# A change to a kernel

A Trainium2 kernel in raw Bass. Each change is traced through the code before it is run; then its result is given, and at the end why.

## The inputs

From the reference program:

~~~python
kernel_name = 'mk_cond_seq_d4_seqx_r2_28f49e'
~~~

The reference program's inputs, by name, type and shape:

~~~text
x: float32 [8, 512, 512]
cond_2048: float32 [8, 1024]
cond_1024: float32 [8, 512]
mask_BxS_ik0: int32 [8, 512]
mask_BxSx1_fk1: float32 [8, 512, 1]
mask_BxS_ff1: float32 [8, 512]
L0_cond_norm_scale: float32 [512]
L0_cond_norm_bias: float32 [512]
L0_cond_Wq: float32 [512, 512]
L0_cond_bq: float32 [512]
L0_cond_Wk: float32 [512, 512]
L0_cond_bk: float32 [512]
L0_cond_Wv: float32 [512, 512]
L0_cond_bv: float32 [512]
L0_cond_film_emb_W: float32 [1024, 1024]
L0_cond_film_emb_b: float32 [1024]
L0_cond_film_norm_scale: float32 [512]
L0_cond_film_norm_bias: float32 [512]
L0_cond_film_out_W: float32 [512, 512]
L0_cond_film_out_b: float32 [512]
L1_cond_ln_w: float32 [512]
L1_cond_ln_b: float32 [512]
L1_cond_Wq: float32 [512, 512]
L1_cond_bq: float32 [512]
L1_cond_Wk: float32 [512, 512]
L1_cond_bk: float32 [512]
L1_cond_Wv: float32 [512, 512]
L1_cond_bv: float32 [512]
L1_cond_W_emb: float32 [1024, 1024]
L1_cond_b_emb: float32 [1024]
L1_cond_ln2_w: float32 [512]
L1_cond_ln2_b: float32 [512]
L1_cond_W_out: float32 [512, 512]
L1_cond_b_out: float32 [512]
L2_cond_norm_w: float32 [512]
L2_cond_norm_b: float32 [512]
L2_cond_q_w: float32 [512, 512]
L2_cond_q_b: float32 [512]
L2_cond_k_w: float32 [512, 512]
L2_cond_k_b: float32 [512]
L2_cond_v_w: float32 [512, 512]
L2_cond_v_b: float32 [512]
L2_cond_emb_w: float32 [1024, 1024]
L2_cond_emb_b: float32 [1024]
L2_cond_sb_norm_w: float32 [512]
L2_cond_sb_norm_b: float32 [512]
L2_cond_out_w: float32 [512, 512]
L2_cond_out_b: float32 [512]
L3_cond_norm1_g: float32 [512]
L3_cond_norm1_b: float32 [512]
L3_cond_norm2_g: float32 [512]
L3_cond_norm2_b: float32 [512]
L3_cond_Wx: float32 [1024, 512]
L3_cond_bx: float32 [1024]
L3_cond_Wz: float32 [1024, 512]
L3_cond_bz: float32 [1024]
L3_cond_Wf: float32 [512, 1024]
L3_cond_bf: float32 [512]
L3_cond_Wada: float32 [1536, 1024]
L3_cond_bada: float32 [1536]
L3_cond_Wc1: float32 [1024, 1024]
L3_cond_bc1: float32 [1024]
L3_cond_Wc2: float32 [1024, 1024]
L3_cond_bc2: float32 [1024]
L3_cond_Wdbc1: float32 [96, 1024]
L3_cond_Wdt1: float32 [1024, 64]
L3_cond_bdt1: float32 [1024]
L3_cond_Alog1: float32 [1024, 16]
L3_cond_Dp1: float32 [1024]
L3_cond_Wdbc2: float32 [96, 1024]
L3_cond_Wdt2: float32 [1024, 64]
L3_cond_bdt2: float32 [1024]
L3_cond_Alog2: float32 [1024, 16]
L3_cond_Dp2: float32 [1024]
~~~

## The kernel

This version passes the check below. Parts that the changes do not touch are left out, as marked.

~~~python
import concourse.bass as bass
from concourse import mybir
from contextlib import ExitStack
F32 = mybir.dt.float32
I32 = mybir.dt.int32
ALU = mybir.AluOpType
ACT = mybir.ActivationFunctionType
AX = mybir.AxisListType
P = 128
B = 8
T = 512
D = 512
# ... lines 13 to 15 left out
TT = T // P
DT = D // P
ET = E // P
# ... lines 19 to 22 left out
G2, B2, BX, BC, BZ, BDT, DPC = 0, 4, 8, 16, 32, 40, 56
# ... lines 24 to 35 left out
        at = self.first[name] + k
# ... lines 37 to 39 left out
        at = self.first[name] + k - ring
# ... lines 41 to 47 left out
    at = [i[0] for i in plan].index(first)
# ... lines 49 to 51 left out
    before = (b + 1) * count(plan) + count(plan[:at])
# ... lines 53 to 67 left out
        sb = lambda n, s, t=F32: ctx.enter_context(nc.sbuf_tensor("pro_" + n, s, t))
        sem = lambda n: sems.take("pro_" + n)
        cond = sb("cond", [B, E])
        ident = sb("ident", [P, P])
        silu_t = sb("silu_t", [P, ET, B])
        w_mod = [sb(f"w_mod{i}", [P, ET, 512]) for i in range(2)]
        cols = sb("cols", [P, 3, 8 * DT])
# ... lines 75 to 163 left out
                def turn(i):
                    pe.wait_ge(fused_ready, i + 1)
                    if i >= 2:
                        pe.wait_ge(tile_ready, i - 1)
                    for k in range(DT):
                        last = pe.transpose(banks[6 + i % 2][:, k * P:(k + 1) * P],
                                            wz_all[i // ET][:, i % ET, k * P:(k + 1) * P], ident[:, :])
                    last.then_inc(tile_full, 1)
# ... lines 172 to 267 left out
                dve.tensor_tensor(mod_all["bzc"][:, :], banks[5][:, 0:16], mod_all["ssm_cols"][:, BC:BC + 16], ALU.add
                                  ).then_inc(bzc_ready, 1)
# ... lines 270 to 275 left out
def attention_layer(nc, sems, d, mod_all, banks, layer, x_in, x_out):
# ... lines 277 to 291 left out
    HG = 4
    NG = H // HG
    UNITS = TT * H
    with ExitStack() as ctx:
        sb = lambda n, s, t=F32: ctx.enter_context(nc.sbuf_tensor(pre + n, s, t))
        sem = lambda n: sems.take(pre + n)
        w = [sb(f"w{i}", [P, DT, D]) for i in range(4)]
        cols = sb("cols", [P, 8 * DT])
        rows = sb("rows", [P, 3, D])
        ident = sb("ident", [P, P])
# ... lines 302 to 347 left out
        q_sum_ready, v_ready, out_ready = sem("q_sum_ready"), sem("v_ready"), sem("out_ready")
# ... lines 349 to 390 left out
        def attention_pe(pe, b):
            pe.wait_ge(*wait_drained(b - 1, "Q", DT - 1))
            pe.wait_ge(*wait_drained(b - 1, "O", TT - 1))
            def scores(g):
                quad, t = g // TT, g % TT
# ... lines 396 to 432 left out
        def attention_act(act, b):
            def exps(g):
                for i in range(HG):
# ... lines 436 to 438 left out
                    act.activation(prob[:, u % (2 * HG), :], prob[:, u % (2 * HG), :], ACT.Exp, scale=-1.0,
                                   bias=s_max[:, u:u + 1],
# ... lines 441 to 481 left out
        with nc.Block() as block:
# ... lines 483 to 546 left out
            def _(act):
# ... lines 548 to 569 left out
                def body(b, pair, j, last):
# ... lines 571 to 583 left out
                    for k in range(DT):
                        drain(b, "TY", k, h_t[:, k, :], ACT.Silu,
                              scale=mod_all["gain"][:, layer, k, bass.ds(b, 1)],
                              bias=mod_all["shift"][:, layer, k, bass.ds(b, 1)])
# ... lines 588 to 802 left out
def softmax_layer(nc, sems, d, mod_all, banks, x_in, x_out):
    layer, H = 2, 16
    dh = D // H
    HG = 4
    GROUPS = (H // HG) * TT
# ... lines 808 to 811 left out
    order = [(name, 0, k) for name in ("T", "K", "Q", "V") for k in range(4)]
    start, slots = len(order), {}
    for b in range(B):
        around = [("YT", b - 1), ("T", b + 1), ("K", b + 1), ("TY", b - 1), ("Q", b + 1), ("O", b - 1), ("V", b + 1)]
        mine = [(name, c, k) for name, c in around for k in range(4)]
        for i, part in enumerate(mine):
            if 0 <= part[1] < B:
                at = 2 + i * 2 * (GROUPS - 1) // len(mine)
# ... lines 820 to 828 left out
    with ExitStack() as ctx:
        sb = lambda n, s: ctx.enter_context(nc.sbuf_tensor("l2_" + n, s, F32))
        sem = lambda n: sems.take("l2_" + n)
        two = range(2)
        w = [sb(f"w{i}", [P, DT, D]) for i in range(4)]
        cols = sb("cols", [P, 8 * DT])
        rows = sb("rows", [P, 2, D])
        ident = sb("ident", [P, P])
# ... lines 837 to 871 left out
        y_rstd_ready, yn_ready, q_sum_ready, out_ready = sem("y_rstd"), sem("yn"), sem("q_sum"), sem("out_ready")
# ... lines 873 to 875 left out
        with nc.Block() as block:
# ... lines 877 to 942 left out
            def _(act):
                act.wait_ge(const_loaded, 4 * 16)
                col = lambda v, k: cols[:, v * DT + k:v * DT + k + 1]
                def drain(name, b, k):
# ... lines 947 to 955 left out
                    else:
                        ins = act.activation(h_t[:, k, :], f_bank, ACT.Silu, scale=mod_all["gain"][:, layer, k, b:b + 1],
                                             bias=mod_all["shift"][:, layer, k, b:b + 1])
                    ins.then_inc(drained["act"], 1)
                def exps(step, i):
# ... lines 961 to 964 left out
                    act.activation(prob[:, u % (2 * HG), :], prob[:, u % (2 * HG), :], ACT.Exp, scale=-1.0,
                                   bias=s_max[:, u % (2 * HG):u % (2 * HG) + 1],
                                   accum_out=q_sum[b % 2][:, g % TT, h:h + 1]).then_inc(p_ready, 1)
                def turned(step, i):
# ... lines 969 to 995 left out
            def _(pe):
                pe.wait_ge(const_loaded, 4 * 16)
                wq, wk, wv, wo = w
                def filler(name, b, k):
                    at = place[name, b, k]
# ... lines 1001 to 1033 left out
                def scores(step):
                    b, g = step // GROUPS, step % GROUPS
                    quad, t = g // TT, g % TT
# ... lines 1037 to 1045 left out
                def turn(step, i):
                    u = step * HG + i
                    pe.wait_ge(p_ready, u + 1)
                    if i >= 2:
                        pe.wait_ge(pt_ready[0], step * 2 + i - 1)
                    elif step >= 1:
                        pe.wait_ge(pt_ready[1], step * 2 - 1 + i)
                    for m in range(TT):
                        last = pe.transpose(t_banks[u % 2][:, m * P:(m + 1) * P],
                                            prob[:, u % (2 * HG), m * P:(m + 1) * P], ident[:, :])
                    last.then_inc(pt_full, 1)
                def values(step):
                    b, g = step // GROUPS, step % GROUPS
                    quad, t = g // TT, g % TT
# ... lines 1060 to 1096 left out
            def _(dve):
# ... lines 1098 to 1164 left out
                def turned(step, i):
# ... lines 1166 to 1170 left out
                def y_copy(quad):
# ... lines 1172 to 1174 left out
                    dve.tensor_copy(y_t[:, quad % DT, :], v_bank).then_inc(y_drained, 1)
# ... lines 1176 to 1178 left out
                for part in order[:start]:
                    drain(*part)
                for i in range(HG):
                    maxima(0, i)
                for step in range(STEPS):
# ... lines 1184 to 1196 left out
                    for part in slots.get((step, 0), []):
                        drain(*part)
# ... lines 1199 to 1210 left out
                    for part in slots.get((step, 1), []):
                        drain(*part)
# ... lines 1213 to 1220 left out
def front_layer(nc, sems, d, mod_all, banks, x_in):
    with ExitStack() as ctx:
        sb = lambda n, s: ctx.enter_context(nc.sbuf_tensor("fr_" + n, s, F32))
        sem = lambda n: sems.take("fr_" + n)
        two = range(2)
        ident = sb("ident", [P, P])
# ... lines 1227 to 1238 left out
        mx = sb("mx", [P, ET, T])
# ... lines 1240 to 1247 left out
        cols = mod_all["ssm_cols"]
        const_loaded, half_ready, wx_loaded = sem("const_loaded"), sem("half_ready"), sem("wx_loaded")
        x_loaded, ada_loaded = [sem(f"x_loaded{j}") for j in two], [sem(f"ada_loaded{j}") for j in two]
        stats_ready, mv_ready, var_ready, rstd_ready = sem("stats"), sem("mv"), sem("var"), sem("rstd")
        stats2_ready, mv2_ready, var2_ready, rstd2_ready = sem("stats2"), sem("mv2"), sem("var2"), sem("rstd2")
        norm_ready, scale_ready, xs_ready, xn_ready = sem("norm"), sem("scale"), sem("xs"), sem("xn")
# ... lines 1254 to 1258 left out
        with nc.Block() as block:
            @block.sync
            def _(sp):
# ... lines 1262 to 1267 left out
                sp.dma_start(ident[:, :], d["ident"]).then_inc(const_loaded, 16)
# ... lines 1269 to 1277 left out
                for b in range(B):
# ... lines 1279 to 1293 left out
                    for h in range(2):
                        sp.wait_ge(mx_ready, b * ET + h * 4 + 4)
                        sp.dma_start(d["mx_d"][b, h * 4:(h + 1) * 4].rearrange("m p t -> p m t"),
                                     mx[:, h * 4:(h + 1) * 4, :]).then_inc(mx_stored, 16)
# ... lines 1298 to 1303 left out
            def _(pool):
                pool.memset(minus_half[:, :], -0.5).then_inc(half_ready, 1)
                pool.wait_ge(half_ready, 1)
                def rsqrt(b, agg, out, agg_sem, var_sem, out_sem):
                    pool.wait_ge(agg_sem, (b + 1) * TT)
                    pool.tensor_scalar(out[:, :], agg[:, :, 1], EPS, 0.0, ALU.add, ALU.add).then_inc(var_sem, 1)
# ... lines 1310 to 1331 left out
            def _(act):
                act.wait_ge(const_loaded, 6 * 16)
                for b in range(B):
                    for k in range(DT):
# ... lines 1336 to 1338 left out
                        act.activation(xn_t[b % 2][:, k, :], banks[k % 2], ACT.Identity, scale=cols[:, G2 + k:G2 + k + 1],
                                       bias=cols[:, B2 + k:B2 + k + 1]).then_inc(t_drained, 1)
# ... lines 1341 to 1386 left out
            def _(dve):
                def drains(b):
                    if b == 0:
                        dve.wait_ge(const_loaded, 6 * 16)
                    for s in range(2):
# ... lines 1392 to 1394 left out
                        dve.tensor_scalar(dbc[s][:, :], banks[2 + s][0:R + N, :], c_bias[:, s:s + 1], None, ALU.add
# ... lines 1396 to 1399 left out
                    dve.tensor_tensor(b_tm[:, :, :, :], banks[4][:, 0:TT * 32].rearrange("p (t s n) -> p t s n", t=TT, s=2),
                                      b_bias[:, :, R + N:R + 2 * N].unsqueeze(1).broadcast_to([P, TT, 2, N]), ALU.add
                                      ).then_inc(b_drained, 1)
                for b in range(B):
# ... lines 1404 to 1414 left out
                    for t in range(TT):
                        dve.tensor_scalar(xs[j][:, t, :], x[j][:, t, :], mv[:, t, 0:1], rstd[:, t:t + 1],
                                          ALU.subtract, ALU.mult).then_inc(norm_ready, 1)
                    for t in range(TT):
                        dve.wait_ge(norm_ready, b * TT + t + 1)
                        dve.tensor_tensor(xs[j][:, t, :], xs[j][:, t, :], ada[j][:, 0, :], ALU.mult
                                          ).then_inc(scale_ready, 1)
                    for t in range(TT):
                        dve.wait_ge(scale_ready, b * TT + t + 1)
                        dve.tensor_tensor(xs[j][:, t, :], xs[j][:, t, :], ada[j][:, 1, :], ALU.add
# ... lines 1425 to 1436 left out
                    for t in range(TT):
                        dve.tensor_scalar(xn[j][:, t, :], xs[j][:, t, :], mv2[:, t, 0:1], rstd2[:, t:t + 1],
                                          ALU.subtract, ALU.mult).then_inc(xn_ready, 1)
                drains(B - 1)
def scan_layer(nc, sems, d, mod_all, wide, x_out):
    SLOTS = B * 2 * ET
    CHUNKS = SLOTS * 8
    QUADS = SLOTS * 4
    DECAYS, STATES, ROWS, WZ = 6, 4, 5, 3
    AHEAD = DECAYS // 2
    CAP = 15.0
    where = lambda slot: (slot // 16, slot // 8 % 2, slot % 8)
    with ExitStack() as ctx:
        sb = lambda n, s: ctx.enter_context(nc.sbuf_tensor("sc_" + n, s, F32))
        sem = lambda n: sems.take("sc_" + n)
        two = range(2)
        ident = sb("ident", [P, P])
        half = sb("half", [P, 64])
        wdt = sb("wdt", [P, 2, ET // 2, P])
        neg_a = sb("neg_a", [P, 2, ET, N])
        w_out = sb("w_out", [P, ET, D])
        cap = sb("cap", [P, 1])
        cap_bias = sb("cap_bias", [P, 2 * ET])
        dp_bias = sb("dp_bias", [P, ET])
        dp_part = sb("dp_part", [P, 2 * ET])
        xn_t = sb("xn_t", [P, DT, T])
        w_z = [sb(f"w_z{i}", [P, DT, P]) for i in range(WZ)]
        dlt = [sb(f"dlt{i}", [P, T]) for i in two]
        b_tm = [sb(f"b_tm{i}", [P, 4, N]) for i in two]
        diag = sb("diag", [P, 8, 4, 64, 2])
        c_rows = [sb(f"c_rows{i}", [P, 4, T]) for i in range(ROWS)]
        soft = sb("soft", [P, T])
        delta = [sb(f"delta{i}", [P, T]) for i in two]
        du = sb("du", [P, T])
# ... lines 1471 to 1478 stand in the diff
        gate = sb("gate", [P, D])
        cols, bzc = mod_all["ssm_cols"], mod_all["bzc"]
        dbu = wide[0:2]
        acc = [wide[2][:, 0:512], wide[2][:, 512:1024]]
        z_bank, s_bank = wide[3][:, 0:512], wide[3][:, 512:1024]
        const_loaded, const_ready, cap_ready = sem("const_loaded"), sem("const_ready"), sem("cap_ready")
        cols_ready = sem("cols_ready")
        w_out_loaded, xn_loaded = sem("w_out_loaded"), sem("xn_loaded")
        w_z_loaded = [sem(f"w_z_loaded{i}") for i in range(WZ)]
        dlt_loaded, b_loaded = [sem(f"dlt_loaded{i}") for i in two], [sem(f"b_loaded{i}") for i in two]
        c_loaded = [sem(f"c_loaded{i}") for i in range(ROWS)]
        mx_loaded, resid_loaded = [sem(f"mx_loaded{i}") for i in two], [sem(f"resid_loaded{i}") for i in two]
        gate_loaded, out_stored = sem("gate_loaded"), [sem(f"out_stored{i}") for i in two]
        diag_ready, dl_full, soft_ready, delta_ready = sem("diag_ready"), sem("dl_full"), sem("soft_ready"), sem("delta_ready")
# ... lines 1493 to 1500 stand in the diff
                sp.dma_start(ident[:, :], d["ident"]).then_inc(const_loaded, 16)
                sp.dma_start(half[:, :], d["half_ident"]).then_inc(const_loaded, 16)
                sp.dma_start(wdt[:, :, :, :].rearrange("p s i n -> p (s i n)"), d["wdt"]).then_inc(const_loaded, 16)
                sp.dma_start(neg_a[:, :, :, :].rearrange("p s k n -> p (s k n)"), d["alog"]).then_inc(const_loaded, 16)
# ... lines 1505 to 1511 left out
                def load_c(quad):
                    r, q = quad // 4, quad % 4
                    sp.dma_start(c_rows[quad % ROWS][:, :, :].rearrange("p n t -> p (n t)"),
                                 d["c_d"][r // 2, r % 2].rearrange("n t -> (n t)").unsqueeze(0)
                                 [:, q * 4 * T:(q + 1) * 4 * T].broadcast_to([P, 4 * T])
                                 ).then_inc(c_loaded[quad % ROWS], 16)
                def load_w(slot):
                    b, s, m = where(slot)
# ... lines 1520 to 1523 left out
                def load_resid(b, t):
                    at = b * TT + t
                    sp.dma_start(resid[t % 2][:, :], d["resid_d"][b, t * P:(t + 1) * P, :]).then_inc(resid_loaded[t % 2], 16)
                def store(b, t):
                    sp.wait_ge(out_ready, b * TT + t + 1)
                    sp.dma_start(x_out[b, t * P:(t + 1) * P, :], resid[t % 2][:, :]).then_inc(out_stored[t % 2], 16)
                def load_gate(b):
                    sp.dma_start(gate[:, :], d["ada_d"][b:b + 1, 2 * D:3 * D].broadcast_to([P, D])
                                 ).then_inc(gate_loaded, 16)
# ... lines 1533 to 1535 left out
                for quad in range(4):
                    load_c(quad)
                load_w(1)
                load_w(2)
                sp.dma_start(w_out[:, :, :], d["wfT"].rearrange("(k p) n -> p k n", p=P)).then_inc(w_out_loaded, 16)
                for slot in range(SLOTS):
                    b, s, m = where(slot)
# ... lines 1543 to 1551 left out
                    if slot + WZ < SLOTS:
                        sp.wait_ge(z_full, slot + 1)
                        load_w(slot + WZ)
                    if s == 1:
                        at = b * ET + m
                        if at >= 2:
                            sp.wait_ge(gated_ready, at - 1)
                        sp.dma_start(mx[m % 2][:, :], d["mx_d"][b, m]).then_inc(mx_loaded[m % 2], 16)
# ... lines 1560 to 1573 stand in the diff
                    if m == 7 and r + 1 < 2 * B:
# ... lines 1575 to 1581 stand in the diff
                    load_resid(B - 1, t)
                for t in range(TT):
                    store(B - 1, t)
# ... lines 1585 to 1590 left out
            def _(pool):
                pool.memset(cap[:, :], CAP).then_inc(cap_ready, 1)
                pool.wait_ge(const_loaded, 4 * 16)
                def build(r, c):
                    if c == 0:
                        pool.wait_ge(b_loaded[r % 2], (r // 2 + 1) * 32)
                    if r >= 1:
                        pool.wait_ge(dbu_full, 4 * (64 * (r - 1) + 56 + c + 1))
                    pool.tensor_tensor(diag[:, c, :, :, :],
                                       b_tm[r % 2][:, :, 2 * c:2 * c + 2].unsqueeze(2).broadcast_to([P, 4, 64, 2]),
                                       half[:, :].unsqueeze(1).unsqueeze(3).broadcast_to([P, 4, 64, 2]), ALU.mult
# ... lines 1602 to 1615 stand in the diff
                for c in range(8):
                    build(0, c)
                for quad in range(QUADS):
                    slot, q = quad // 4, quad % 4
                    b, s, m = where(slot)
                    r = slot // 8
                    pool.wait_ge(scanned, 4 * (quad + 1))
# ... lines 1623 to 1625 left out
                    pool.tensor_tensor(state[quad % STATES][:, :, :], state[quad % STATES][:, :, :],
                                       c_rows[(r * 4 + q) % ROWS][:, :, :], ALU.mult).then_inc(weighted, 1)
                    if m == 7 and r + 1 < 2 * B:
                        build(r + 1, 2 * q)
# ... lines 1630 to 1637 stand in the diff
            @block.scalar
            def _(act):
                act.wait_ge(const_loaded, 4 * 16)
                flat = neg_a[:, :, :, :].rearrange("p s k n -> p (s k n)")
                act.preload_act_table_set("natural_log_exp_and_others")
                act.activation(flat, flat, ACT.Exp).then_inc(const_ready, 1)
                act.wait_ge(const_ready, 1)
                act.activation(flat, flat, ACT.Copy, scale=-1.0).then_inc(const_ready, 1)
                act.wait_ge(const_ready, 2)
                act.wait_ge(cols_ready, 2)
                act.wait_ge(cap_ready, 1)
                def softplus(slot):
                    b, s, m = where(slot)
                    i = s * ET + m
                    act.wait_ge(dl_full, 2 * (slot + 1))
                    if slot >= 1:
                        act.wait_ge(delta_ready, slot)
                    act.activation(soft[:, :], s_bank, ACT.Relu, scale=-1.0, bias=cap_bias[:, i:i + 1]
                                   ).then_inc(soft_ready, 1)
                    act.wait_ge(soft_ready, 3 * slot + 1)
                    act.activation(soft[:, :], soft[:, :], ACT.Exp, scale=-1.0, bias=cap[:, :]).then_inc(soft_ready, 1)
                def softplus_end(slot):
                    act.wait_ge(soft_ready, 3 * slot + 2)
                    act.activation(soft[:, :], soft[:, :], ACT.Ln, bias=1.0).then_inc(soft_ready, 1)
                def direct(slot):
# ... lines 1663 to 1671 stand in the diff
                    if slot >= 2:
                        act.wait_ge(dbu_full, 4 * 8 * (slot - 1))
                    act.activation(du_t[slot % 2][:, :, :].rearrange("p k n -> p (k n)"), s_bank, ACT.Copy
# ... lines 1675 to 1697 stand in the diff
                        if chunk % 8 == 0:
                            act.wait_ge(delta_ready, slot + 1)
                        for i in range(2):
                            step = chunk * 2 + i
                            n = step % N
                            if step >= DECAYS:
                                act.wait_ge(scanned, step - DECAYS + 1)
                            act.activation(decay[step % DECAYS][:, :], delta[slot % 2][:, :], ACT.Exp,
                                           scale=neg_a[:, s, m, n:n + 1]).then_inc(decay_ready, 1)
# ... lines 1707 to 1718 stand in the diff
                def dt_product(slot):
                    b, s, m = where(slot)
                    r, i = slot // 8, m % 2
                    if m == 0:
                        pe.wait_ge(dlt_loaded[r % 2], (r // 2 + 1) * 32)
                    if slot >= 1:
                        pe.wait_ge(du_t_ready, slot)
                    for g in range(2):
                        half_of = slice(g * 64, (g + 1) * 64)
                        pe.matmul(s_bank[half_of, :], wdt[i * R:(i + 1) * R, s, m // 2, half_of],
                                  dlt[r % 2][i * R:(i + 1) * R, :], start=True, stop=True).then_inc(dl_full, 1)
                def z_product(slot, ks):
                    b, s, m = where(slot)
                    if 0 in ks:
                        pe.wait_ge(w_z_loaded[slot % WZ], (slot // WZ + 1) * 16)
                        if s == 0 and m == 0:
                            pe.wait_ge(xn_loaded, (b + 1) * 16)
# ... lines 1736 to 1751 stand in the diff
                def inputs(chunk):
                    slot, c = chunk // 8, chunk % 8
                    r = slot // 8
                    if c == 0:
                        pe.wait_ge(du_t_ready, slot + 1)
                    if slot % 8 == 0:
                        pe.wait_ge(diag_ready, r * 8 + c + 1)
                    if chunk >= 2:
                        pe.wait_ge(scanned, 2 * (chunk - 1))
                    for k in range(4):
                        for i in range(2):
                            rows = slice(i * 64, (i + 1) * 64)
                            to = dbu[chunk % 2][:, i * 512:(i + 1) * 512].rearrange("p (j k n) -> p k j n", k=4, n=2)
                            for g in range(2):
                                cols_to = slice(g * 64, (g + 1) * 64)
                                last = pe.matmul(to[cols_to, k, :, :], du_t[slot % 2][rows, k, cols_to],
                                                 diag[rows, c, k, :, :], start=True, stop=True)
                                if k == 3:
                                    last.then_inc(dbu_full, 1)
                def sums(quad, h):
                    slot, q = quad // 4, quad % 4
# ... lines 1773 to 1780 stand in the diff
                            to = (g + i) % 2
                            ins = pe.matmul(acc[i][to * 64:(to + 1) * 64, :], half[g * 64:(g + 1) * 64, :],
                                            state[quad % STATES][g * 64:(g + 1) * 64, n, :],
                                            start=(q == 0 and h == 0), stop=(q == 3 and h == 1))
                            if h == 1:
# ... lines 1786 to 1805 stand in the diff
                        continue
                    slot, c = chunk // 8, chunk % 8
                    b, s, m = where(slot)
                    if c <= 3 and slot >= 1:
# ... lines 1810 to 1833 stand in the diff
                dve.wait_ge(const_loaded, 4 * 16)
                dve.tensor_scalar(cap_bias[:, :], cols[:, BDT:BDT + 2 * ET], -1.0, CAP, ALU.mult, ALU.add)
                dve.tensor_tensor(dp_part[:, :], bzc[:, :], cols[:, DPC:DPC + 2 * ET], ALU.mult).then_inc(cols_ready, 1)
                dve.wait_ge(cols_ready, 1)
                dve.tensor_tensor(dp_bias[:, :], dp_part[:, 0:ET], dp_part[:, ET:2 * ET], ALU.add
                                  ).then_inc(cols_ready, 1)
                def step_size(slot):
                    b, s, m = where(slot)
                    i = s * ET + m
                    dve.wait_ge(soft_ready, 3 * (slot + 1))
                    dve.scalar_tensor_tensor(delta[slot % 2][:, :], s_bank, cols[:, BDT + i:BDT + i + 1], soft[:, :],
                                             ALU.add, ALU.max).then_inc(delta_ready, 1)
                def scaled_input(slot):
                    b, s, m = where(slot)
                    i = s * ET + m
                    dve.wait_ge(z_full, slot + 1)
                    dve.wait_ge(delta_ready, slot + 1)
                    if slot >= 1:
                        dve.wait_ge(turned, slot)
# ... lines 1853 to 1909 stand in the diff
                    output(B - 1, piece)
def program(nc, d, out):
    with ExitStack() as ctx:
        wide = [ctx.enter_context(nc.psum_tensor(f"wide{i}", [P, 1024], F32)) for i in range(4)]
        banks = [wide[i // 2][:, (i % 2) * 512:(i % 2 + 1) * 512] for i in range(8)]
        sb = lambda n, s: ctx.enter_context(nc.sbuf_tensor(n, s, F32))
        mod_all = {"gain": sb("gain", [P, 3, DT, B]), "shift": sb("shift", [P, 3, DT, B]),
                   "ssm_cols": sb("ssm_cols", [P, 72]), "bzc": sb("bzc", [P, 16])}
# ... lines 1918 to 1941 left out
def kernel(**inputs):
# ... lines 1943 to 1958 left out
    arrays = {
        "x": v["x"],
        "cond": v["cond_2048"],
        "ident": np.eye(P, dtype=np.float32),
# ... lines 1963 to 1977 left out
        "wdt": np.stack([s("Wdt1").T, s("Wdt2").T]).reshape(2, R, ET // 2, 2, P).transpose(3, 1, 0, 2, 4).reshape(P, -1),
# ... lines 1979 to 1998 left out
~~~

## The check

Each version is built for the chip and then run in the instruction-level simulator with its race detector on. The run must end, and the outputs must be finite and agree with the reference within bounds. A version can fail by a data race, a semaphore race, a deadlock, NaN or inf, wrong values, a read of memory that it has not written, or a refusal by the build. The simulator fills memory that was never written with NaN and refuses most reads of bytes that still belong to an earlier tile.

## Change 1, to the kernel above

~~~diff
--- before.py
+++ after.py
@@ -1471,8 +1471,9 @@
         du_t = [sb(f"du_t{i}", [P, 4, P]) for i in two]
         decay = [sb(f"decay{i}", [P, T]) for i in range(DECAYS)]
         state = [sb(f"state{i}", [P, 4, T]) for i in range(STATES)]
-        y_sum = sb("y_sum", [P, ET, T])
-        gated = sb("gated", [P, ET, T])
+        y_sum = [sb(f"y_sum{i}", [P, ET, T]) for i in two]
+        swap = sb("swap", [P, T])
+        o_part = sb("o_part", [P, 256])
         mx = [sb(f"mx{i}", [P, T]) for i in two]
         resid = [sb(f"resid{i}", [P, D]) for i in two]
         o_gated = sb("o_gated", [P, D])
@@ -1493,8 +1494,9 @@
         z_full, z_direct, du_ready, turned, du_t_ready = sem("z_full"), sem("z_direct"), sem("du_ready"), sem("turned"), sem("du_t_ready")
         decay_ready, dbu_full, scanned = sem("decay_ready"), sem("dbu_full"), sem("scanned")
         weighted, summed, swapped = sem("weighted"), sem("summed"), sem("swapped")
-        y_added, gated_ready = sem("y_added"), sem("gated_ready")
-        o_full, o_drained, out_ready = sem("o_full"), sem("o_drained"), sem("out_ready")
+        acc_drained, y_added, gated_ready = sem("acc_drained"), sem("y_added"), sem("gated_ready")
+        o_full, o_halved, o_drained = sem("o_full"), sem("o_halved"), sem("o_drained")
+        o_scaled, out_ready = sem("o_scaled"), sem("out_ready")
         with nc.Block() as block:
             @block.sync
             def _(sp):
@@ -1560,14 +1562,17 @@
                     if s == 1 and m == 6 and b + 1 < B:
                         sp.wait_ge(z_full, 16 * (b + 1))
                         load_xn(b + 1)
-                    if b >= 1:
-                        o, at = b - 1, slot % 16
-                        if at == 0:
+                    for o, at in ((b - 1, slot % 16), (b - 2, slot % 16 + 16)):
+                        if o < 0 or o == B - 1:
+                            continue
+                        if at in (6, 10, 14, 18):
+                            store(o, at // 4 - 1)
+                        if at == 3:
+                            if o >= 1:
+                                sp.wait_ge(out_ready, o * TT)
                             load_gate(o)
-                        if at in (4, 6, 8, 10):
-                            store(o, at // 2 - 2)
-                        if at in (0, 2, 4, 6):
-                            t = at // 2
+                        if at in (2, 6, 10, 14):
+                            t = at // 4
                             if o * TT + t >= 2:
                                 sp.wait_ge(out_stored[t % 2], (o * 2 + t // 2) * 16)
                             load_resid(o, t)
@@ -1575,7 +1580,8 @@
                         for q in range(1, 4):
                             sp.wait_ge(weighted, 4 * slot + q)
                             load_c(4 * (r + 1) + q)
-                sp.wait_ge(o_drained, (B - 1) * 2 * TT)
+                store(B - 2, TT - 1)
+                sp.wait_ge(out_ready, (B - 1) * TT)
                 load_gate(B - 1)
                 for t in range(2):
                     sp.wait_ge(out_stored[t], (B - 1) * 32)
@@ -1602,14 +1608,16 @@
                                        ).then_inc(diag_ready, 1)
                 def gating(slot):
                     b, s, m = where(slot)
-                    pool.wait_ge(y_added, 2 * (slot + 1))
+                    pool.wait_ge(y_added, slot + 1)
                     pool.wait_ge(mx_loaded[m % 2], (b * 4 + m // 2 + 1) * 16)
-                    if m == 0 and b >= 1:
-                        pool.wait_ge(o_full, b * 2 * TT)
-                    pool.tensor_tensor(gated[:, m, :], y_sum[:, m, :], mx[m % 2][:, :], ALU.mult
+                    pool.tensor_tensor(y_sum[b % 2][:, m, :], y_sum[b % 2][:, m, :], mx[m % 2][:, :], ALU.mult
                                        ).then_inc(gated_ready, 1)
                 def output(b, t):
                     pool.wait_ge(o_drained, 2 * (b * TT + t + 1))
+                    if t == 0:
+                        pool.wait_ge(gate_loaded, (b + 1) * 16)
+                    pool.tensor_tensor(o_gated[:, :], o_gated[:, :], gate[:, :], ALU.mult).then_inc(o_scaled, 1)
+                    pool.wait_ge(o_scaled, b * TT + t + 1)
                     pool.wait_ge(resid_loaded[t % 2], (b * 2 + t // 2 + 1) * 16)
                     pool.tensor_tensor(resid[t % 2][:, :], resid[t % 2][:, :], o_gated[:, :], ALU.add
                                        ).then_inc(out_ready, 1)
@@ -1630,8 +1638,11 @@
                         build(r + 1, 2 * q + 1)
                     if q == 3 and slot >= 1 and where(slot - 1)[1] == 1:
                         gating(slot - 1)
-                    if q == 1 and b >= 1 and slot % 16 in (3, 5, 7, 9):
-                        output(b - 1, (slot % 16 - 3) // 2)
+                    if q == 1 and b >= 1 and slot % 16 in (5, 9, 13):
+                        output(b - 1, slot % 16 // 4 - 1)
+                    if q == 1 and b >= 2 and slot % 16 == 1:
+                        output(b - 2, TT - 1)
+                output(B - 2, TT - 1)
                 gating(SLOTS - 1)
                 for t in range(TT):
                     output(B - 1, t)
@@ -1663,9 +1674,9 @@
                     b, s, m = where(slot)
                     if s == 0:
                         act.wait_ge(du_ready, slot + 1)
-                        if b >= 1:
-                            act.wait_ge(gated_ready, (b - 1) * ET + m + 1)
-                        act.activation(y_sum[:, m, :], z_bank, ACT.Identity, scale=cols[:, DPC + m:DPC + m + 1],
+                        if b >= 2:
+                            act.wait_ge(o_full, (b - 2) * 4 * TT + (4 * TT - 1 if m < 4 else 4 * TT))
+                        act.activation(y_sum[b % 2][:, m, :], z_bank, ACT.Identity, scale=cols[:, DPC + m:DPC + m + 1],
                                        bias=dp_bias[:, m:m + 1]).then_inc(z_direct, 1)
                 def turned_du(slot):
                     act.wait_ge(turned, slot + 1)
@@ -1675,23 +1686,21 @@
                                    ).then_inc(du_t_ready, 1)
                 def swap_sums(slot):
                     act.wait_ge(summed, 16 * (slot + 1))
-                    if slot + 2 < SLOTS:
-                        act.wait_ge(delta_ready, slot + 3)
-                    else:
-                        act.wait_ge(y_added, 2 * slot)
+                    if slot >= 1:
+                        act.wait_ge(y_added, slot)
                     for g in range(2):
-                        act.activation(s_bank[g * 64:(g + 1) * 64, :], acc[1][(1 - g) * 64:(2 - g) * 64, :], ACT.Copy
+                        act.activation(swap[g * 64:(g + 1) * 64, :], acc[1][(1 - g) * 64:(2 - g) * 64, :], ACT.Copy
                                        ).then_inc(swapped, 1)
+                def half_output(piece):
+                    act.wait_ge(o_full, 2 * piece + 1)
+                    if piece >= 1:
+                        act.wait_ge(o_drained, piece)
+                    act.activation(o_part[:, :], z_bank[:, 0:256], ACT.Copy).then_inc(o_halved, 1)
                 softplus(0)
                 softplus_end(0)
                 direct(0)
                 turned_du(0)
                 for chunk in range(CHUNKS + 8):
-                    slot, c = (chunk - AHEAD) // 8, (chunk - AHEAD) % 8
-                    if chunk >= AHEAD and c == 3 and slot >= 1:
-                        swap_sums(slot - 1)
-                    if chunk >= AHEAD and c == 5 and slot + 1 < SLOTS:
-                        turned_du(slot + 1)
                     if chunk < CHUNKS:
                         slot = chunk // 8
                         b, s, m = where(slot)
@@ -1707,12 +1716,17 @@
                     if chunk < AHEAD:
                         continue
                     slot, c = (chunk - AHEAD) // 8, (chunk - AHEAD) % 8
+                    b, s, m = where(slot)
                     if c == 0 and slot + 1 < SLOTS:
                         softplus(slot + 1)
-                    if c == 1 and slot + 1 < SLOTS:
                         softplus_end(slot + 1)
+                    if c == 3 and slot >= 1:
+                        swap_sums(slot - 1)
                     if c == 4 and slot + 1 < SLOTS:
                         direct(slot + 1)
+                        turned_du(slot + 1)
+                    if c == 7 and b >= 1 and slot % 2 == 0 and slot < SLOTS:
+                        half_output((b - 1) * 2 * TT + slot % 16 // 2)
             @block.tensor
             def _(pe):
                 pe.wait_ge(const_loaded, 4 * 16)
@@ -1736,16 +1750,17 @@
                         if slot >= 1:
                             pe.wait_ge(z_direct, slot)
                             pe.wait_ge(du_ready, slot)
-                        if b >= 1 and slot % 16 >= 3:
-                            pe.wait_ge(o_drained, (b - 1) * 2 * TT + min(slot % 16 - 2, 2 * TT))
+                        part = slot - 18
+                        if part >= 0 and part % 2 == 0:
+                            pe.wait_ge(o_halved, part // 2 + 1)
+                        if part >= 0 and part % 2 == 1:
+                            pe.wait_ge(o_drained, part // 2 + 1)
                     for k in ks:
                         last = pe.matmul(z_bank, w_z[slot % WZ][:, k, :], xn_t[:, k, :], start=(k == 0), stop=(k == DT - 1))
                     if DT - 1 in ks:
                         last.then_inc(z_full, 1)
                 def turn(slot):
                     pe.wait_ge(du_ready, slot + 1)
-                    if slot >= 2:
-                        pe.wait_ge(y_added, 2 * (slot - 1))
                     for k in range(4):
                         last = pe.transpose(s_bank[:, k * P:(k + 1) * P], du[:, k::4], ident[:, :])
                     last.then_inc(turned, 1)
@@ -1773,8 +1788,8 @@
                     if h == 0:
                         pe.wait_ge(weighted, quad + 1)
                         if q == 0 and slot >= 1:
+                            pe.wait_ge(acc_drained, slot)
                             pe.wait_ge(swapped, 2 * slot)
-                            pe.wait_ge(y_added, 2 * slot - 1)
                     for i in range(2):
                         n = 2 * h + i
                         for g in range(2):
@@ -1786,20 +1801,18 @@
                                 ins.then_inc(summed, 1)
                 def output(b, piece, ks):
                     t, h = piece // 2, piece % 2
-                    if 0 in ks:
-                        if b == 0:
-                            pe.wait_ge(w_out_loaded, 16)
-                        pe.wait_ge(gated_ready, (b + 1) * ET)
-                        pe.wait_ge(o_drained, b * 2 * TT + piece)
+                    if b == 0 and piece == 0 and ks[0] == 0:
+                        pe.wait_ge(w_out_loaded, 16)
+                    pe.wait_ge(gated_ready, b * ET + ks[-1] + 1)
                     for k in ks:
-                        last = pe.matmul(z_bank[:, 0:256], gated[:, k, t * P:(t + 1) * P],
-                                         w_out[:, k, h * 256:(h + 1) * 256], start=(k == 0), stop=(k == ET - 1))
-                    if ET - 1 in ks:
-                        last.then_inc(o_full, 1)
+                        last = pe.matmul(z_bank[:, 0:256], y_sum[b % 2][:, k, t * P:(t + 1) * P],
+                                         w_out[:, k, h * 256:(h + 1) * 256], start=(k == ks[0]), stop=(k == ks[-1]))
+                    last.then_inc(o_full, 1)
                 dt_product(0)
                 z_product(0, range(DT))
                 turn(0)
-                for chunk in range(-1, CHUNKS + 8):
+                dt_product(1)
+                for chunk in range(-1, CHUNKS + 4):
                     if chunk + 1 < CHUNKS:
                         inputs(chunk + 1)
                     if chunk < 0:
@@ -1810,24 +1823,22 @@
                         sums(4 * slot - 2 + c // 2, c % 2)
                     if slot == SLOTS:
                         continue
-                    if slot + 1 < SLOTS:
-                        if c == 0:
-                            dt_product(slot + 1)
-                        if c in (1, 3):
-                            z_product(slot + 1, range(c - 1, c + 1))
-                        if c == 5:
-                            turn(slot + 1)
+                    if c in (0, 2) and slot + 1 < SLOTS:
+                        z_product(slot + 1, range(c, c + 2))
+                    if c == 4 and slot + 1 < SLOTS:
+                        turn(slot + 1)
                     if c == 5:
                         sums(4 * slot, 0)
                         sums(4 * slot, 1)
                     if c >= 6:
                         sums(4 * slot + 1, c - 6)
-                    if 1 <= b and 1 <= slot % 16 <= 8 and c >= 6:
-                        if c == 6:
-                            pe.wait_ge(du_ready, slot + 2)
-                            pe.wait_ge(z_direct, slot + 2)
-                        output(b - 1, slot % 16 - 1, range(4 * c - 24, 4 * c - 20))
+                    if c == 6 and b >= 1:
+                        pe.wait_ge(z_direct, min(slot + 2, SLOTS))
+                        output(b - 1, slot % 16 // 2, range(slot % 2 * 4, slot % 2 * 4 + 4))
+                    if c == 7 and slot + 2 < SLOTS:
+                        dt_product(slot + 2)
                 for piece in range(2 * TT):
+                    pe.wait_ge(o_drained, (B - 1) * 2 * TT + piece)
                     output(B - 1, piece, range(ET))
             @block.vector
             def _(dve):
@@ -1853,57 +1864,66 @@
                     dve.scalar_tensor_tensor(du[:, :], z_bank, bzc[:, i:i + 1], delta[slot % 2][:, :],
                                              ALU.add, ALU.mult).then_inc(du_ready, 1)
                     if s == 1:
-                        dve.wait_ge(y_added, 2 * (slot - 7))
-                        dve.scalar_tensor_tensor(y_sum[:, m, :], z_bank, cols[:, DPC + i:DPC + i + 1], y_sum[:, m, :],
+                        y = y_sum[b % 2][:, m, :]
+                        dve.wait_ge(y_added, slot - 7)
+                        dve.scalar_tensor_tensor(y, z_bank, cols[:, DPC + i:DPC + i + 1], y,
                                                  ALU.mult, ALU.add).then_inc(z_direct, 1)
                 def add_sums(slot):
                     b, s, m = where(slot)
+                    y = y_sum[b % 2][:, m, :]
                     dve.wait_ge(summed, 16 * (slot + 1))
                     dve.wait_ge(z_direct, slot + 1)
-                    dve.tensor_tensor(y_sum[:, m, :], acc[0], y_sum[:, m, :], ALU.add).then_inc(y_added, 1)
+                    dve.tensor_tensor(y, acc[0], y, ALU.add).then_inc(acc_drained, 1)
                 def add_swapped(slot):
                     b, s, m = where(slot)
+                    y = y_sum[b % 2][:, m, :]
                     dve.wait_ge(swapped, 2 * (slot + 1))
-                    dve.wait_ge(y_added, 2 * slot + 1)
-                    dve.tensor_tensor(y_sum[:, m, :], s_bank, y_sum[:, m, :], ALU.add).then_inc(y_added, 1)
+                    dve.wait_ge(acc_drained, slot + 1)
+                    dve.tensor_tensor(y, swap[:, :], y, ALU.add).then_inc(y_added, 1)
                 def output(b, piece):
                     t, h = piece // 2, slice(piece % 2 * 256, (piece % 2 + 1) * 256)
-                    if piece == 0:
-                        dve.wait_ge(gate_loaded, (b + 1) * 16)
-                    dve.wait_ge(o_full, b * 2 * TT + piece + 1)
+                    at = b * 2 * TT + piece
+                    if b < B - 1:
+                        dve.wait_ge(o_full, 2 * (at + 1))
+                        dve.wait_ge(o_halved, at + 1)
+                    else:
+                        dve.wait_ge(o_full, 2 * (B - 1) * 2 * TT + piece + 1)
                     if b * TT + t >= 1:
                         dve.wait_ge(out_ready, b * TT + t)
-                    dve.tensor_tensor(o_gated[:, h], z_bank[:, 0:256], gate[:, h], ALU.mult).then_inc(o_drained, 1)
-                def scans(chunk):
+                    if b < B - 1:
+                        dve.tensor_tensor(o_gated[:, h], z_bank[:, 0:256], o_part[:, :], ALU.add).then_inc(o_drained, 1)
+                    else:
+                        dve.tensor_copy(o_gated[:, h], z_bank[:, 0:256]).then_inc(o_drained, 1)
+                def scan(chunk, i):
                     slot, quad = chunk // 8, chunk // 2
                     s = slot // 8 % 2
                     order = slice(None, None, -1 if s else 1)
-                    dve.wait_ge(dbu_full, 4 * (chunk + 1))
-                    if chunk % 2 == 0 and quad >= STATES:
-                        dve.wait_ge(summed, 4 * (quad - STATES + 1))
+                    if i == 0:
+                        dve.wait_ge(dbu_full, 4 * (chunk + 1))
+                        if chunk % 2 == 0 and quad >= STATES:
+                            dve.wait_ge(summed, 4 * (quad - STATES + 1))
                     pair = dbu[chunk % 2][:, :].rearrange("p (t n) -> p n t", n=2)
-                    for i in range(2):
-                        step = chunk * 2 + i
-                        dve.wait_ge(decay_ready, step + 1)
-                        dve.tensor_tensor_scan(state[quad % STATES][:, step % 4, order], decay[step % DECAYS][:, order],
-                                               pair[:, i, order], 0.0, ALU.mult, ALU.add).then_inc(scanned, 1)
+                    step = chunk * 2 + i
+                    dve.wait_ge(decay_ready, step + 1)
+                    dve.tensor_tensor_scan(state[quad % STATES][:, step % 4, order], decay[step % DECAYS][:, order],
+                                           pair[:, i, order], 0.0, ALU.mult, ALU.add).then_inc(scanned, 1)
                 step_size(0)
                 scaled_input(0)
                 for chunk in range(CHUNKS):
-                    scans(chunk)
                     slot, c = chunk // 8, chunk % 8
                     b, s, m = where(slot)
-                    if slot + 1 < SLOTS:
-                        if c == 2:
-                            step_size(slot + 1)
-                    if c == 3 and slot >= 1:
+                    scan(chunk, 0)
+                    if c == 4 and slot >= 1:
                         add_sums(slot - 1)
-                    if c == 4 and slot >= 1:
+                    scan(chunk, 1)
+                    if c == 1 and slot + 1 < SLOTS:
+                        step_size(slot + 1)
+                    if c == 3 and slot + 1 < SLOTS:
+                        scaled_input(slot + 1)
+                    if c == 5 and slot >= 1:
                         add_swapped(slot - 1)
-                    if c == 4 and slot + 1 < SLOTS:
-                        scaled_input(slot + 1)
-                    if c == 0 and b >= 1 and 2 <= slot % 16 <= 9:
-                        output(b - 1, slot % 16 - 2)
+                    if c == 7 and b >= 1 and slot % 2 == 1:
+                        output(b - 1, slot % 16 // 2)
                 add_sums(SLOTS - 1)
                 add_swapped(SLOTS - 1)
                 for piece in range(2 * TT):
~~~

### Trace

1. Hunks in order.
- Allocation: `y_sum` becomes two [P, ET, T] buffers, `gated` goes, `swap` [P, T] and `o_part` [P, 256] come.
- Semaphores: `acc_drained`, `o_halved`, `o_scaled` are new.
- SP: the schedule of `store`, `load_gate` and `load_resid` moves, as does the tail.
- Pool: `gating` works in place on `y_sum[b % 2]`; `output` multiplies by `gate`; its slots move.
- ACT: `direct` waits on `o_full`; `swap_sums` writes SBUF; `half_output` is new; the order in the loop changes.
- PE: `z_product`, `turn`, `sums` and `output` waits change; `dt_product` runs two slots ahead; each output piece of the batches before the last is split into two halves of k.
- DVE: counts of `y_added`, `output`, and scans split by i.

2. Space. Does the growth fit? Per partition in bytes: ident 512, half 256, wdt 4096, neg_a 1024, w_out 16384, small columns about 164, xn_t 8192, w_z 6144, dlt 4096, b_tm 512, diag 16384, c_rows 40960, soft 2048, delta 4096, du 2048, du_t 4096, decay 12288, state 32768, y_sum 32768, swap 2048, o_part 1024, mx 4096, resid 4096, o_gated 2048, gate 2048. That is 204196; `mod_all` adds 1120, about 205316. The Trainium skill's SBUF page gives about 208 KiB usable, 212992. It fits with over 7 KiB to spare.

3. `s_bank`. Writers are `dt_product` and `turn`; readers are the Relu, `step_size` and `turned_du`. `dt_product(slot+2)` at c=7 waits `du_t_ready` slot+2, so `turned_du(slot+1)` has read. `turn(slot+1)` at c=4 waits `du_ready` slot+2, behind `step_size(slot+1)`, itself behind all three soft_ready counts. The removed `y_added` wait in `turn` guarded the old swap through `s_bank`; swap now lives in SBUF. Closed.

4. Start-up. `dt_product(1)` waits `du_t_ready` 1, from `turned_du(0)`, which needs `turn(0)` issued before it on PE. `softplus(1)` comes at ACT chunk 3, after decays whose scans need only `inputs(0)`. No cycle.

5. `acc`. `sums(4*slot, 0)` at c=5 waits `acc_drained` slot and `swapped` 2*slot. DVE gives the first at c=4, after `summed` 16*slot, which PE finishes at chunk 8*slot+3. PE reaches that with scans through 8*slot+2 done. ACT swaps at virtual c=3, having issued decays through 8*slot+6, which need scans only through 8*slot+3. `swap` is rewritten after `y_added` slot, the previous `add_swapped`. For slot 127, ACT's last virtual chunk is CHUNKS+4, so `swap_sums(127)` runs, and PE's CHUNKS+4 range covers c=0..3 of slot 128, the last four sums. Closed.

6. `z_bank` between products and output halves. At slot S, c=6, PE waits `z_direct` S+2. The `du_ready` wait was removed: can the first read still be open? `turn(S+1)` at c=4, same queue, already waited `du_ready` S+2. Closed.

7. The next write is `z_product(S+2)` at slot S+1, c=0. S=16: argument 18, part=0, waits `o_halved` 1, which `half_output(0)` gives. S=17: argument 19, part=1, waits `o_drained` 1, which DVE gives at slot 17, c=7. S=126: `z_product(128)` does not exist; slot 127's output would overwrite the half only after `z_product(127)`... that call is at slot 126, c=0, before output half S=126, so it does not separate slots 126 and 127.

8. Correction of step 7's doubt: `z_product(S+2)` is what carries the `o_halved` wait, and for S=126 it is absent. Does the output at slot 127, c=6 then write `z_bank` with no wait for `half_output` of slot 126? The call `output(6, 7, range(4, 8))` waits `z_direct` min(129, 128)=128, met already by `direct`/`scaled_input(127)` at slot 126, c=3, and `gated_ready` 56, long met. What else on PE between 126 c=6 and 127 c=6 follows ACT's `half_output` at virtual chunk 8*126+7=1015?

9. Transitive orders for that pair. ACT issues `half_output(55)` at loop chunk 1018, after decays for 1018 and before decays for 1019. PE at chunk 1022 (slot 127, c=6) first runs `inputs(1023)`, which waits `scanned` 2*1022=2044: scans through chunk 1021. Those DVE scans wait `decay_ready` 2044, decays of chunk 1021, issued by ACT after `half_output`. ACT is strict FIFO by the skill's PSUM page. PE at 127, c=5 also waits `swapped` 2*127, from `swap_sums(126)` at ACT virtual 127, c=3, after `half_output` too. So the copy is earlier in an in-order engine whose later increments PE has seen. The read is ordered, in the same way that decay chains order other pairs here; `half_output` itself increments `o_halved`, and later ACT increments follow it in queue.

10. Is completion implied? A later ACT instruction's increment in a FIFO engine comes after the earlier one in order; and DVE's `scaled_input` style dependence elsewhere relies on explicit waits. `swap_sums(126)` itself waits `y_added` 126, not `o_halved`. The Trainium skill describes ScalarE as strict FIFO, with a per-instruction bubble between instructions; dozens of ACT instructions lie between. The pair closes on engine order rather than on `o_halved`.

11. The tail. PE's last pieces wait `o_drained` 56+piece; DVE drains piece 55 at slot 127, c=7. `o_full` totals 7*8*2=112, and DVE waits 112+piece+1. `gated_ready` 64 comes from `gating(127)`, after Pool's `output(6, 3)`. No cycle.

12. `y_sum`. `direct` for b≥2 waits `o_full` (b-2)*16+15 for m<4, the piece-7 half over k 0..3, and +16 for m≥4. b=2, m=0: issued at slot 31, c=4; count 15 falls at slot 30, c=6. m=4: issued at slot 35; count 16 at slot 31. PE output waits `gated_ready` b*8+ks[-1]+1: slot 17 needs 8, from `gating(15)` in Pool slot 16, q=3, after `add_swapped(15)` at DVE slot 16, c=5. `scaled_input` for s=1 waits `y_added` slot-7, the s=0 pass.

13. `z_direct` has ACT and DVE increments. `z_product(8)` waits `z_direct` 8 before `z_full` 9 lets DVE increment; back to ACT, `direct(16)` waits `du_ready` 17, behind DVE's queue. Ordered.

14. `o_gated`, `o_part`. Pool outputs t=0,1,2 at slots 5, 9, 13 and t=3 at slot 1 of the next batch, after DVE drains at 3, 7, 11, 15. DVE's t=1 write at slot 5, c=7 waits `out_ready` 1, from Pool slot 5, q=1. `half_output` waits `o_drained` piece before rewriting `o_part`. Pool's in-place multiply is followed by a wait on `o_scaled`.

15. SP. load_resid at 2, 6, 10, 14; stores at 6, 10, 14, 18; gate at 3 after `out_ready` o*4. For o=1, t=1 at slot 38: `out_stored[1]` 32 needs store(0, 3), issued at slot 34. After the loop store(6, 3), then waits of 224 on each parity: 14 stores each. The dlt loads stand in left-out lines; nothing printed shows a conflict.

16. Operands: ACT's half-partition copies go PSUM to SBUF; DVE's add takes one PSUM input; Pool touches SBUF only. All legal.

17. Weighing. No fault holds up. The riskiest access is the output write at slot 127 over `half_output`'s read, closed by `pe.wait_ge(swapped, 2 * slot)` and the scans behind later decays on ACT's FIFO. A pass is forecast; the residual risk is a race there.

Verdict before the run: it passes the check (chance of passing: 83 in 100).

### Result

The version passed the check. It also gave the right result on a Trainium2 chip.

## Why change 1 passed

A near version deadlocked:

~~~text
DeadlockException: Deadlock detected!
simulate(): machine quiescent with 19 timeline(s) still parked — deadlock:
  core 0 I-20565: parked on SemWait { wait: SyncWait { sync_type: semaphore, id: 130, ant_name: Some("sc_z_full"), wait_mode: sem_ge_imm, wait_value: Some(3), wait_reg: None }, receive_overhead_ns: 0 }
  core 0 I-21321: parked on SemWait { wait: SyncWait { sync_type: semaphore, id: 136, ant_name: Some("sc_scanned"), wait_mode: sem_ge_imm, wait_value: Some(20), wait_reg: None }, receive_overhead_ns: 35 }
[cut]
~~~

From that version to this one (the hunks that bear on the fault; 12 others are left out):

~~~diff
--- before.py
+++ after.py
@@ -1670,14 +1671,12 @@
                     act.wait_ge(soft_ready, 3 * slot + 2)
                     act.activation(soft[:, :], soft[:, :], ACT.Ln, bias=1.0).then_inc(soft_ready, 1)
-                def seed(slot):
+                def direct(slot):
                     b, s, m = where(slot)
-                    i = s * ET + m
-                    act.wait_ge(du_ready, slot + 1)
-                    if slot >= 1:
-                        act.wait_ge(acc_drained, slot)
-                    else:
-                        act.wait_ge(acc_opened, 4)
-                    act.activation(acc[0], z_bank, ACT.Identity, scale=cols[:, DPC + i:DPC + i + 1],
-                                   bias=dp_bias[:, i:i + 1]).then_inc(acc_seeded, 1)
+                    if s == 0:
+                        act.wait_ge(du_ready, slot + 1)
+                        if b >= 2:
+                            act.wait_ge(o_full, (b - 2) * 4 * TT + (4 * TT - 1 if m < 4 else 4 * TT))
+                        act.activation(y_sum[b % 2][:, m, :], z_bank, ACT.Identity, scale=cols[:, DPC + m:DPC + m + 1],
+                                       bias=dp_bias[:, m:m + 1]).then_inc(z_direct, 1)
                 def turned_du(slot):
                     act.wait_ge(turned, slot + 1)
@@ -1687,13 +1686,9 @@
                                    ).then_inc(du_t_ready, 1)
                 def swap_sums(slot):
-                    b, s, m = where(slot)
                     act.wait_ge(summed, 16 * (slot + 1))
-                    if s == 0 and b >= 2:
-                        act.wait_ge(o_full, (b - 2) * 4 * TT + (4 * TT - 1 if m < 4 else 4 * TT))
-                    if s == 1 and b * ET + m >= 1:
-                        act.wait_ge(y_added, b * ET + m)
-                    to = y_sum[b % 2][:, m, :] if s == 0 else swap[:, :]
+                    if slot >= 1:
+                        act.wait_ge(y_added, slot)
                     for g in range(2):
-                        act.activation(to[g * 64:(g + 1) * 64, :], acc[1][(1 - g) * 64:(2 - g) * 64, :], ACT.Copy
+                        act.activation(swap[g * 64:(g + 1) * 64, :], acc[1][(1 - g) * 64:(2 - g) * 64, :], ACT.Copy
                                        ).then_inc(swapped, 1)
                 def half_output(piece):
@@ -1729,5 +1724,5 @@
                         swap_sums(slot - 1)
                     if c == 4 and slot + 1 < SLOTS:
-                        seed(slot + 1)
+                        direct(slot + 1)
                         turned_du(slot + 1)
                     if c == 7 and b >= 1 and slot % 2 == 0 and slot < SLOTS:
@@ -1873,12 +1864,14 @@
                     dve.scalar_tensor_tensor(du[:, :], z_bank, bzc[:, i:i + 1], delta[slot % 2][:, :],
                                              ALU.add, ALU.mult).then_inc(du_ready, 1)
+                    if s == 1:
+                        y = y_sum[b % 2][:, m, :]
+                        dve.wait_ge(y_added, slot - 7)
+                        dve.scalar_tensor_tensor(y, z_bank, cols[:, DPC + i:DPC + i + 1], y,
+                                                 ALU.mult, ALU.add).then_inc(z_direct, 1)
                 def add_sums(slot):
                     b, s, m = where(slot)
                     y = y_sum[b % 2][:, m, :]
-                    if s == 0:
-                        dve.wait_ge(swapped, 2 * (slot + 1))
-                    else:
-                        dve.wait_ge(summed, 16 * (slot + 1))
-                        dve.wait_ge(acc_drained, slot - 7)
+                    dve.wait_ge(summed, 16 * (slot + 1))
+                    dve.wait_ge(z_direct, slot + 1)
                     dve.tensor_tensor(y, acc[0], y, ALU.add).then_inc(acc_drained, 1)
                 def add_swapped(slot):
~~~

The dangerous place is ACT's step before `turned_du(slot + 1)`. In the near version `seed(1)` waits `acc_drained` 1, which only `add_sums(0)` gives. That waits `swapped` 2 from `swap_sums(0)`, and ACT issues `swap_sums(0)` at the next slot's c=3, after `seed(1)` at c=4. ACT thus waits on its own later instruction. `turned_du(1)` sits behind it, so `inputs(8)` lacks `du_t_ready` 2, PE never reaches `z_product(2)`, and scans stop at 16.

The message fits: a wait for `sc_z_full` 3 matches SP's `load_w(5)`, and `sc_scanned` 20 matches Pool's quad 4. These owners are likely; the printed lines name neither the engines nor the ACT pair.

The passing `direct` writes `y_sum`, not `acc[0]`, and for slot 1 waits only `act.wait_ge(du_ready, slot + 1)`. DVE gives that in `scaled_input(1)` at chunk 3. `add_sums` now waits `z_direct` and `summed`, and the accumulator's drain no longer gates `direct(1)`.

The deciding rule, from the code and the skill's strict-FIFO statement for ScalarE, is that an in-order engine must not wait on a result needing its own later instruction.

The trace in hindsight. The forecast was right. No single step decided it: step 5 places the swap at c=3 and counts the scans it needs, and step 4 clears start-up, but no step sets `direct(slot + 1)` against the later `swap_sums(slot)`, the order that broke the near version.

Step 10 is false: "dozens of ACT instructions lie between". Between `half_output(55)` and `swap_sums(126)` lie eight decays, two each for chunks 1019 to 1022. The ordering in step 9 needs only one later increment, so the conclusion stands.

Step 15 rested partly on left-out lines for the dlt loads. The check's pass settles the doubt over slot 127's output for the simulator; the right chip result shows no failure in that run.

To carry over. When a seeding or draining step moves on an in-order engine, follow each of its waits to the producer and check that no link needs an instruction issued later on that same engine.
